# A change to a kernel

A Trainium2 kernel in raw Bass. Each change is traced through the code before it is run; then its result is given, and at the end why.

## The kernel

This version passes the check below.

~~~python
from contextlib import ExitStack
import concourse.bass as bass
from concourse import mybir
ALU = mybir.AluOpType
ACT = mybir.ActivationFunctionType
AX = mybir.AxisListType
F32 = mybir.dt.float32
F32R = mybir.dt.float32r
I32 = mybir.dt.int32
U32 = mybir.dt.uint32
P = 128
EPS = 1e-5
NONE, SR, TSR, NR, EMPTY = range(5)
ROUTES = 4
def build_cond_mlp(nc, x, cond, w1_nr, b1_nr, w2_nr, b2_nr, w1_tsr, b1_tsr, w2_tsr, b2_tsr,
                   w1_sr, b1_sr, w2_sr, b2_sr, w3_sr, b3_sr, gamma, beta, out):
    B, T, H = x.shape
    KT = H // P
    HT = w1_sr.shape[1] // P
    PER = 512 // T
    TT = PER * T // P
    ROWS = P // PER
    SLOTS = B // PER + ROUTES - 1
    NROWS = B * ROWS
    POOL_TT = TT - 1
    assert KT == 2 and HT == 4 and TT * ROWS == T and TT == 4 and B % PER == 0
    with ExitStack() as ctx:
        def sb(name, shape, dt=F32):
            return ctx.enter_context(nc.sbuf_tensor(name, shape, dt))
        def sem(name):
            return ctx.enter_context(nc.semaphore(name))
        w1_raw = sb("w1_raw", [P, KT, 2 * 512])
        w1_hi = sb("w1_hi", [P, KT, 2 * 512], F32R)
        w1_lo = sb("w1_lo", [P, KT, 2 * 512], F32R)
        w2_raw = sb("w2_raw", [P, HT, H])
        w2_hi = sb("w2_hi", [P, HT, H], F32R)
        w2_lo = sb("w2_lo", [P, HT, H], F32R)
        wf_raw = sb("wf_raw", [P, ROUTES - 1, KT, H])
        wf_hi = sb("wf_hi", [P, ROUTES * KT * H], F32R)
        wf_lo = sb("wf_lo", [P, ROUTES * KT * H], F32R)
        bias_rows = sb("bias_rows", [16, P])
        bias_cols = sb("bias_cols", [P, 16])
        bf_raw = sb("bf_raw", [2, ROUTES * H])
        bf_round = sb("bf_round", [2, ROUTES * H], F32R)
        bf_parts = sb("bf_parts", [P, ROUTES * H], F32R)
        minus_row = sb("minus_row", [2, 1])
        ones2 = sb("ones2", [P, P], F32R)
        gamma_b = sb("gamma_b", [P, H])
        beta_b = sb("beta_b", [P, H])
        ident = sb("ident", [P, P])
        half = sb("half", [P, TT])
        warm = sb("warm", [1, 1])
        warm_x = sb("warm_x", [P, 512], F32R)
        cond_col = sb("cond_col", [B, 1], I32)
        key = sb("key", [B, 1])
        route_id = sb("route_id", [B, ROUTES])
        own = sb("own", [B, ROUTES])
        before = sb("before", [B, ROUTES])
        tri = sb("tri", [B, B])
        ones_b = sb("ones_b", [B, B])
        steps_of = sb("steps_of", [B, ROUTES, PER])
        over = sb("over", [B, ROUTES, PER])
        over_before = sb("over_before", [B, ROUTES, PER])
        base = sb("base", [B, 1])
        rank_of = sb("rank_of", [B, ROUTES])
        rank = sb("rank", [B, 1])
        full = sb("full", [B, PER])
        passed = sb("passed", [B, PER])
        nth = sb("nth", [B, 1])
        in_place = sb("in_place", [B, 1])
        slot_id = sb("slot_id", [B, SLOTS])
        in_slot = sb("in_slot", [B, SLOTS])
        row_place = sb("row_place", [B, P])
        row_val = sb("row_val", [B, P])
        row_at = sb("row_at", [B, P])
        load_idx = sb("load_idx", [P, SLOTS], I32)
        store_idx = sb("store_idx", [P, SLOTS], I32)
        groups = sb("groups", [1, ROUTES])
        zeros = sb("zeros", [1, ROUTES])
        ends = sb("ends", [1, ROUTES])
        ended = sb("ended", [1, SLOTS, ROUTES])
        cls_f = sb("cls_f", [1, SLOTS])
        cls_tab = sb("cls_tab", [1, SLOTS], I32)
        xs = [sb(f"xs{s}", [P, TT, H]) for s in range(SLOTS)]
        x_hi = [sb(f"x_hi{p}", [P, KT, 512], F32R) for p in range(2)]
        x_lo = [sb(f"x_lo{p}", [P, KT, 512], F32R) for p in range(2)]
        h_hi = sb("h_hi", [P, HT, 512], F32R)
        h_lo = sb("h_lo", [P, HT, 512], F32R)
        f_hi = [sb(f"f_hi{p}", [P, KT, 512], F32R) for p in range(2)]
        f_lo = [sb(f"f_lo{p}", [P, KT, 512], F32R) for p in range(2)]
        stats = sb("stats", [P, TT, 6])
        diff, diff2, m2, mean_h = (sb(n, [P, TT]) for n in ("diff", "diff2", "m2", "mean_h"))
        neg_mean = sb("neg_mean", [P, SLOTS, TT])
        hvar = sb("hvar", [P, SLOTS, TT])
        rstd = sb("rstd", [P, SLOTS, TT])
        shift = sb("shift", [P, SLOTS, TT])
        def psum(name, banks):
            return ctx.enter_context(nc.psum_tensor(name, [P, banks, 512], F32))
        ps_x = psum("ps_x", KT)
        ps_a = [psum(f"ps_a{m}", 1) for m in range(2)]
        ps_b = psum("ps_b", 1)
        ps_f = psum("ps_f", 2)
        ps_z = psum("ps_z", 1)
        cond_in = sem("cond_in")
        w_in = [sem(f"w_in{i}") for i in range(7)]
        rows_in = sem("rows_in")
        bf_in = sem("bf_in")
        bcast_in = sem("bcast_in")
        consts = sem("consts")
        pool_step = sem("pool_step")
        zeroed = sem("zeroed")
        dve_step = sem("dve_step")
        own_done = sem("own_done")
        counts_ps = sem("counts_ps")
        place_done = sem("place_done")
        rows_ps = sem("rows_ps")
        load_idx_done = sem("load_idx_done")
        store_idx_done = sem("store_idx_done")
        tab_done = sem("tab_done")
        rows_t = sem("rows_t")
        bias_done = sem("bias_done")
        bf_rounded = sem("bf_rounded")
        bf_done = sem("bf_done")
        w_hi_done = sem("w_hi_done")
        wf_hi_done = sem("wf_hi_done")
        w_lo_done = sem("w_lo_done")
        wf_lo_done = sem("wf_lo_done")
        gamma_done = sem("gamma_done")
        x_loaded = [sem(f"x_loaded{s}") for s in range(SLOTS)]
        xT_ready = sem("xT_ready")
        x_hi_done = sem("x_hi_done")
        x_lo_done = sem("x_lo_done")
        mm_ready = sem("mm_ready")
        gelu_done = sem("gelu_done")
        low_done = sem("low_done")
        f_ready = sem("f_ready")
        y_done = sem("y_done")
        bn_done = sem("bn_done")
        agg_step = sem("agg_step")
        mv_done = sem("mv_done")
        rstd_step = sem("rstd_step")
        rstd_done = sem("rstd_done")
        z_done = sem("z_done")
        gam_pool, gam_dve = sem("gam_pool"), sem("gam_dve")
        o_pool, o_dve = sem("o_pool"), sem("o_dve")
        stored = [sem(f"stored{s}") for s in range(SLOTS)]
        CONSTS = 10
        WARM = 10
        EARLY = 3
        HID = 6
        SHORT, SHORT_STEP = (4, 6), (4, 2)
        def w_part(raw, src, hi, lo):
            return raw, src.rearrange("(k p) n -> p k n", p=P), hi, lo
        def w1_part(lo, hi, src):
            return w_part(w1_raw[:, :, lo:hi], src, w1_hi[:, :, lo:hi], w1_lo[:, :, lo:hi])
        def wf_part(n, route, src):
            cols = slice(route * KT * H, (route + 1) * KT * H)
            return w_part(wf_raw[:, n], src, wf_hi[:, cols].rearrange("p (k n) -> p k n", k=KT),
                          wf_lo[:, cols].rearrange("p (k n) -> p k n", k=KT))
        W_L1 = [w1_part(0, 512, w1_sr), w_part(w2_raw[:, :, :], w2_sr, w2_hi[:, :, :], w2_lo[:, :, :]),
                w1_part(512, 768, w1_tsr), w1_part(768, 1024, w1_nr)]
        W_F = [wf_part(0, SR, w3_sr), wf_part(1, TSR, w2_tsr), wf_part(2, NR, w2_nr)]
        L1_COL = {SR: 0, TSR: 512, NR: 768}
        L1_WAIT = {SR: 1, TSR: 3, NR: 4}
        def upto_x(g):
            return g + 2
        counts_pt = ps_a[0][0:B, 0, 0:ROUTES]
        ranks_pt = ps_a[0][0:B, 0, ROUTES:2 * ROUTES]
        rows_pt = ps_b[:, 0, 0:SLOTS]
        bias_pt = ps_a[1][:, 0, 0:16]
        block = ctx.enter_context(nc.Block())
        def spread(row, tiles):
            return row[:, :].rearrange("p (a h) -> p a h", a=1).broadcast_to([P, tiles, H])
        def load_classes(eng, name):
            regs = [eng.alloc_register(f"{name}{s}") for s in range(SLOTS)]
            eng.load(regs, cls_tab[0:1, 0:SLOTS])
            return [eng.snap(r, min_val=0, max_val=EMPTY) for r in regs]
        def pool_tiles(last_two):
            return 1 if last_two else POOL_TT
        def by_place(eng, cls, g, work):
            if g + 2 < SLOTS:
                with eng.If(cls[g + 2] < EMPTY):
                    work(g, False)
                with eng.Else():
                    work(g, True)
            else:
                work(g, True)
        @block.sync
        def _(sp):
            sp.dma_start(cond_col[:, :], cond.rearrange("(b a) -> b a", a=1)).then_inc(cond_in, 16)
            for i in (0, 1):
                sp.dma_start(W_L1[i][0], W_L1[i][1]).then_inc(w_in[i], 16)
            sp.dma_start(W_F[0][0], W_F[0][1]).then_inc(w_in[4], 16)
            sp.wait_ge(zeroed, 2)
            for r, b in ((SR, b3_sr), (TSR, b2_tsr), (NR, b2_nr)):
                sp.dma_start(bf_raw[:, r * H:(r + 1) * H], b.rearrange("(a n) -> a n", a=1).broadcast_to([2, H])
                             ).then_inc(bf_in, 16)
            for dst, b in ((gamma_b, gamma), (beta_b, beta)):
                sp.dma_start(dst[:, :], b.rearrange("(a n) -> a n", a=1).broadcast_to([P, H])
                             ).then_inc(bcast_in, 16)
            sp.wait_ge(x_loaded[0], 16)
            for i in (2, 3):
                sp.dma_start(W_L1[i][0], W_L1[i][1]).then_inc(w_in[i], 16)
            for i in (1, 2):
                sp.dma_start(W_F[i][0], W_F[i][1]).then_inc(w_in[4 + i], 16)
            sp.wait_ge(tab_done, 1)
            cls = load_classes(sp, "sp_cls")
            for s in range(SLOTS):
                with sp.If(cls[s] < EMPTY):
                    sp.wait_ge(stored[s], 16)
                with sp.Else():
                    pass
        @block.gpsimd
        def _(pool):
            nc.gpsimd.iota(route_id[:, :], [[-1, ROUTES]], base=NR, channel_multiplier=0,
                           allow_small_or_imprecise_dtypes=True).then_inc(consts, 1)
            nc.gpsimd.memset(ones_b[:, :], 1.0).then_inc(consts, 1)
            nc.gpsimd.memset(tri[:, :], 1.0).then_inc(pool_step, 1)
            nc.gpsimd.memset(bias_rows[:, :], 0.0).then_inc(zeroed, 1)
            pool.wait_ge(pool_step, 1)
            nc.gpsimd.affine_select(out=tri[:, :], in_=tri[:, :], compare_op=ALU.is_ge, fill=0.0,
                                    base=-1, pattern=[[1, B]], channel_multiplier=-1).then_inc(consts, 1)
            nc.gpsimd.iota(steps_of[:, :, :], [[0, ROUTES], [PER, PER]], base=0, channel_multiplier=0,
                           allow_small_or_imprecise_dtypes=True).then_inc(consts, 1)
            nc.gpsimd.iota(full[:, :], [[PER, PER]], base=PER, channel_multiplier=0,
                           allow_small_or_imprecise_dtypes=True).then_inc(consts, 1)
            nc.gpsimd.iota(slot_id[:, :], [[1, SLOTS]], base=0, channel_multiplier=0,
                           allow_small_or_imprecise_dtypes=True).then_inc(consts, 1)
            nc.gpsimd.iota(row_place[:, :], [[1, PER], [0, ROWS]], base=0, channel_multiplier=0,
                           allow_small_or_imprecise_dtypes=True).then_inc(consts, 1)
            nc.gpsimd.iota(row_val[:, :], [[0, PER], [1, ROWS]], base=-NROWS, channel_multiplier=ROWS,
                           allow_small_or_imprecise_dtypes=True).then_inc(consts, 1)
            nc.gpsimd.iota(minus_row[:, :], [[0, 1]], base=0, channel_multiplier=-1,
                           allow_small_or_imprecise_dtypes=True).then_inc(consts, 1)
            nc.gpsimd.memset(ident[:, :], 0.0).then_inc(pool_step, 1)
            pool.wait_ge(pool_step, 2)
            nc.gpsimd.affine_select(out=ident[:, :], in_=ident[:, :], compare_op=ALU.not_equal, fill=1.0,
                                    base=0, pattern=[[-1, P]], channel_multiplier=1).then_inc(consts, 1)
            nc.gpsimd.memset(bf_raw[:, :], 0.0).then_inc(zeroed, 1)
            nc.gpsimd.memset(half[:, :], -0.5).then_inc(pool_step, 1)
            x_rows = x.rearrange("b (q t) h -> (b q) (t h)", t=TT)
            out_rows = out.rearrange("b (q t) h -> (b q) (t h)", t=TT)
            def gather(s):
                nc.gpsimd.indirect_dma_start(
                    out=xs[s][:, :, :].rearrange("p t h -> p (t h)"), out_offset=None, in_=x_rows,
                    in_offset=bass.IndirectOffsetOnAxis(ap=load_idx[:, s:s + 1], axis=0)
                ).then_inc(x_loaded[s], 16)
            pool.wait_ge(load_idx_done, 1)
            for s in range(EARLY):
                gather(s)
            none = slice(NONE * KT * H, (NONE + 1) * KT * H)
            for w in (wf_hi, wf_lo):
                nc.gpsimd.memset(w[:, none].bitcast(F32), 0.0).then_inc(wf_lo_done, 1)
            for i, (raw, _, hi, lo) in enumerate(W_F):
                pool.wait_ge(wf_hi_done, i + 1)
                nc.gpsimd.tensor_tensor(lo.rearrange("p k n -> p (k n)"), raw.rearrange("p k n -> p (k n)"),
                                        hi.bitcast(F32).rearrange("p k n -> p (k n)"), ALU.subtract
                                        ).then_inc(wf_lo_done, 1)
            for s in range(EARLY, SLOTS):
                gather(s)
            pool.wait_ge(bcast_in, 16 * 2)
            nc.gpsimd.tensor_scalar(gamma_b[:, :], gamma_b[:, :], float(H) ** 0.5, None, ALU.mult
                                    ).then_inc(gamma_done, 1)
            pool.wait_ge(gamma_done, 1)
            pool.wait_ge(pool_step, 3)
            pool.wait_ge(tab_done, 1)
            cls = load_classes(pool, "pool_cls")
            last_row = pool.alloc_register("last_row")
            pool.reg_mov(last_row, NROWS - 1)
            def gamma_beta(g, last_two):
                n = pool_tiles(last_two)
                tiles = xs[g][:, 0:n, :]
                pool.wait_ge(z_done, TT * g + (2 if last_two else TT))
                nc.gpsimd.tensor_tensor(tiles, tiles, spread(gamma_b, n), ALU.mult).then_inc(gam_pool, 1)
                pool.wait_ge(gam_pool, g + 1)
                nc.gpsimd.tensor_tensor(tiles, tiles, spread(beta_b, n), ALU.add).then_inc(o_pool, 1)
            for g in range(SLOTS + 1):
                if g < SLOTS:
                    with pool.If(cls[g] < EMPTY):
                        pool.wait_ge(mv_done, g + 1)
                        nc.gpsimd.tensor_tensor(rstd[:, g, :], hvar[:, g, :], half[:, :], ALU.pow
                                                ).then_inc(rstd_step, 1)
                        pool.wait_ge(rstd_step, g + 1)
                        nc.gpsimd.tensor_tensor(shift[:, g, :], rstd[:, g, :], neg_mean[:, g, :], ALU.mult
                                                ).then_inc(rstd_done, 1)
                if g > 0:
                    with pool.If(cls[g - 1] < EMPTY):
                        by_place(pool, cls, g - 1, gamma_beta)
                        if g == 1:
                            pool.wait_ge(store_idx_done, 1)
                        pool.wait_ge(o_pool, g)
                        pool.wait_ge(o_dve, 2 * g)
                        nc.gpsimd.indirect_dma_start(
                            out=out_rows,
                            out_offset=bass.IndirectOffsetOnAxis(ap=store_idx[:, g - 1:g], axis=0),
                            in_=xs[g - 1][:, :, :].rearrange("p t h -> p (t h)"), in_offset=None,
                            bounds_check=last_row, oob_is_err=False).then_inc(stored[g - 1], 16)
                    with pool.Else():
                        pass
        @block.scalar
        def _(act):
            act.wait_ge(zeroed, 1)
            for row, b in ((4 * SR, b1_sr), (4 * TSR, b1_tsr), (4 * NR, b1_nr), (14, b2_sr)):
                n = b.shape[0] // P
                act.dma_start(bias_rows[row:row + n, :], b.rearrange("(m p) -> m p", p=P)).then_inc(rows_in, 16)
            act.wait_ge(consts, CONSTS)
            nc.scalar.activation(warm[:, :], ident[0:1, 0:1], ACT.Gelu)
            def w_high(i):
                act.wait_ge(w_in[i], 16)
                nc.scalar.activation(W_L1[i][2], W_L1[i][0], ACT.Copy).then_inc(w_hi_done, 1)
            def wf_high(i):
                act.wait_ge(w_in[4 + i], 16)
                nc.scalar.activation(W_F[i][2], W_F[i][0], ACT.Copy).then_inc(wf_hi_done, 1)
            def other_routes():
                for i in (2, 3):
                    w_high(i)
                for i in (1, 2):
                    wf_high(i)
            def x_high(g):
                act.wait_ge(xT_ready, upto_x(g))
                nc.scalar.activation(x_hi[g % 2][:, :, :], ps_x[:, :, :], ACT.Copy).then_inc(x_hi_done, 1)
            def gelu(bank, hi, bias, nth, count):
                act.wait_ge(mm_ready, nth)
                nc.scalar.activation(hi, bank, ACT.Gelu, bias=bias)
                nc.scalar.activation(bank, bank, ACT.Gelu, bias=bias).then_inc(gelu_done, count)
            def normed(g, last_two):
                for t in (TT - 1, *range(TT - 1)):
                    dst = xs[g][:, t, :]
                    if t == TT - 1:
                        dst = ps_z[:, 0, 0:H]
                    elif last_two and t > 0:
                        dst = ps_x[:, g % 2, (t - 1) * H:t * H]
                    nc.scalar.activation(dst, xs[g][:, t, :], ACT.Identity, bias=shift[:, g, t:t + 1],
                                         scale=rstd[:, g, t:t + 1]).then_inc(z_done, 1)
            w_high(0)
            w_high(1)
            wf_high(0)
            act.wait_ge(bf_in, 16 * 3)
            nc.scalar.activation(bf_round[:, :], bf_raw[:, :], ACT.Copy).then_inc(bf_rounded, 1)
            for kt in range(KT):
                act.wait_ge(xT_ready, kt + 1)
                nc.scalar.activation(x_hi[0][:, kt, :], ps_x[:, kt, :], ACT.Copy).then_inc(x_hi_done, 1)
            act.wait_ge(bias_done, 1)
            act.wait_ge(tab_done, 1)
            cls = load_classes(act, "act_cls")
            def next_x(s):
                if s + 1 < SLOTS:
                    with act.If(cls[s + 1] < EMPTY):
                        x_high(s + 1)
                    with act.Else():
                        pass
            for s in range(SLOTS + 2):
                if s > 0:
                    next_x(s)
                if s < SLOTS:
                    f = f_hi[s % 2]
                    with act.If(cls[s] < TSR):
                        bias_at = act.snap(cls[s].with_bounds(max_val=SR) * 4)
                        banks = (ps_a[0], ps_a[1], ps_b, ps_a[0])
                        for m in range(HT):
                            gelu(banks[m][:, 0, :], h_hi[:, m, :], bias_cols[:, bass.ds(bias_at + m, 1)],
                                 HID * s + m + 1, 1)
                            if s == 0 and m == 0:
                                next_x(0)
                        if s == 0:
                            other_routes()
                    with act.Else():
                        with act.If(cls[s] < EMPTY):
                            if s == 0:
                                other_routes()
                            bias_at = act.snap(cls[s].with_bounds(max_val=NR) * 4)
                            for m in range(2):
                                gelu(ps_a[m][:, 0, :], f[:, m, :], bias_cols[:, bass.ds(bias_at + m, 1)],
                                     HID * s + SHORT[m], SHORT_STEP[m])
                                if s == 0 and m == 0:
                                    next_x(0)
                        with act.Else():
                            pass
                if s >= 2:
                    g = s - 2
                    with act.If(cls[g] < EMPTY):
                        act.wait_ge(rstd_done, g + 1)
                        if g > 0:
                            act.wait_ge(o_dve, 2 * g)
                        by_place(act, cls, g, normed)
                    with act.Else():
                        pass
                if s < SLOTS:
                    with act.If(cls[s] < TSR):
                        for m, bank in ((0, ps_a[1]), (1, ps_b)):
                            gelu(bank[:, 0, :], f[:, m, :], bias_cols[:, 14 + m:15 + m], HID * s + HT + m + 1, 1)
        @block.vector
        def _(dve):
            step = [0]
            def chain(ins):
                step[0] += 1
                ins.then_inc(dve_step, 1)
                dve.wait_ge(dve_step, step[0])
            nc.vector.memset(zeros[:, :], 0.0)
            nc.vector.memset(bf_parts[:, :].bitcast(F32), 0.0)
            nc.vector.memset(ones2[:, :].bitcast(F32), 1.0)
            nc.vector.memset(warm_x[:, :].bitcast(F32), 1.0)
            dve.wait_ge(cond_in, 16)
            chain(nc.vector.tensor_scalar(key[:, :], cond_col[:, :].bitcast(U32), float(NR), None, ALU.min))
            dve.wait_ge(consts, CONSTS)
            nc.vector.tensor_scalar(own[:, :], route_id[:, :], key[:, 0:1], None, ALU.is_equal
                                    ).then_inc(own_done, 1)
            nc.vector.tensor_scalar(before[:, :], route_id[:, :], key[:, 0:1], None, ALU.is_gt)
            dve.wait_ge(own_done, 1)
            dve.wait_ge(counts_ps, 1)
            nc.vector.tensor_tensor(rank_of[:, :], ranks_pt, own[:, :], ALU.mult).then_inc(dve_step, 1)
            nc.vector.tensor_tensor(
                over[:, :, :], counts_pt.rearrange("b (r a) -> b r a", a=1).broadcast_to([B, ROUTES, PER]),
                steps_of[:, :, :], ALU.is_gt).then_inc(dve_step, 1)
            step[0] += 2
            dve.wait_ge(dve_step, step[0] - 1)
            nc.vector.tensor_reduce(rank[:, :], rank_of[:, :], AX.X, ALU.add).then_inc(dve_step, 1)
            dve.wait_ge(dve_step, step[0])
            nc.vector.tensor_tensor(
                over_before[:, :, :], over[:, :, :],
                before[:, :].rearrange("b (r a) -> b r a", a=1).broadcast_to([B, ROUTES, PER]), ALU.mult
            ).then_inc(dve_step, 1)
            step[0] += 2
            dve.wait_ge(dve_step, step[0] - 1)
            nc.vector.tensor_scalar(passed[:, :], full[:, :], rank[:, 0:1], None, ALU.is_le).then_inc(dve_step, 1)
            dve.wait_ge(dve_step, step[0])
            nc.vector.tensor_reduce(base[:, :], over_before[:, :, :], AX.XY, ALU.add).then_inc(dve_step, 1)
            step[0] += 2
            dve.wait_ge(dve_step, step[0] - 1)
            chain(nc.vector.tensor_reduce(nth[:, :], passed[:, :], AX.X, ALU.add))
            chain(nc.vector.scalar_tensor_tensor(out=in_place[:, :], in0=nth[:, :], scalar=-float(PER),
                                                 in1=rank[:, :], op0=ALU.mult, op1=ALU.add))
            nc.vector.tensor_scalar(in_slot[:, :], slot_id[:, :], base[:, 0:1], nth[:, 0:1],
                                    ALU.subtract, ALU.is_equal).then_inc(place_done, 1)
            nc.vector.scalar_tensor_tensor(out=row_at[:, :], in0=row_place[:, :], scalar=in_place[:, 0:1],
                                           in1=row_val[:, :], op0=ALU.is_equal, op1=ALU.mult
                                           ).then_inc(place_done, 1)
            chain(nc.vector.tensor_reduce(groups[:, :], over[0:1, :, :], AX.X, ALU.add))
            chain(nc.vector.tensor_tensor_scan(ends[:, :], groups[:, :], zeros[:, :], 0.0, ALU.add, ALU.add))
            dve.wait_ge(rows_ps, 1)
            nc.vector.tensor_scalar(load_idx[:, :], rows_pt, float(NROWS), float(NROWS - 1), ALU.add, ALU.min
                                    ).then_inc(load_idx_done, 1)
            nc.vector.tensor_scalar(store_idx[:, :], rows_pt, float(NROWS), None, ALU.add
                                    ).then_inc(store_idx_done, 1)
            for r in range(ROUTES):
                nc.vector.tensor_scalar(ended[:, :, r], slot_id[0:1, :], ends[:, r:r + 1], None, ALU.is_ge
                                        ).then_inc(dve_step, 1)
            step[0] += ROUTES
            dve.wait_ge(dve_step, step[0])
            chain(nc.vector.tensor_reduce(cls_f[:, :], ended[:, :, :], AX.X, ALU.add))
            nc.vector.tensor_copy(cls_tab[:, :], cls_f[:, :]).then_inc(tab_done, 1)
            dve.wait_ge(rows_t, 1)
            nc.vector.tensor_copy(bias_cols[:, :], bias_pt).then_inc(bias_done, 1)
            def w_low(i):
                dve.wait_ge(w_hi_done, i + 1)
                nc.vector.tensor_tensor(W_L1[i][3], W_L1[i][0], W_L1[i][2].bitcast(F32), ALU.subtract
                                        ).then_inc(w_lo_done, 1)
            def x_low(g):
                dve.wait_ge(x_hi_done, upto_x(g))
                nc.vector.tensor_tensor(x_lo[g % 2][:, :, :], ps_x[:, :, :], x_hi[g % 2][:, :, :].bitcast(F32),
                                        ALU.subtract).then_inc(x_lo_done, 1)
            def low(bank, hi, lo, nth, count):
                dve.wait_ge(gelu_done, nth)
                nc.vector.tensor_tensor(lo, bank, hi.bitcast(F32), ALU.subtract).then_inc(low_done, count)
            def y_and_moments(g):
                dve.wait_ge(f_ready, 2 * g + 2)
                nc.vector.tensor_tensor(xs[g][:, :, :], ps_f[:, :, :].rearrange("p b (t h) -> p (b t) h", t=2),
                                        xs[g][:, :, :], ALU.add).then_inc(y_done, 1)
                dve.wait_ge(y_done, g + 1)
                for t in range(TT):
                    nc.vector.bn_stats(stats[:, t, :], xs[g][:, t, :]).then_inc(bn_done, 1)
                mean_e, m2_e, mean_o, m2_o = (stats[:, :, c] for c in (1, 2, 4, 5))
                dve.wait_ge(bn_done, TT * g + TT)
                nc.vector.tensor_tensor(diff[:, :], mean_e, mean_o, ALU.subtract).then_inc(agg_step, 1)
                nc.vector.tensor_tensor(m2[:, :], m2_e, m2_o, ALU.add).then_inc(agg_step, 1)
                nc.vector.tensor_scalar(mean_h[:, :], mean_e, -0.5, None, ALU.mult).then_inc(agg_step, 1)
                dve.wait_ge(agg_step, 4 * g + 1)
                nc.vector.scalar_tensor_tensor(out=diff2[:, :], in0=diff[:, :], scalar=H / 4.0, in1=diff[:, :],
                                               op0=ALU.mult, op1=ALU.mult).then_inc(agg_step, 1)
                dve.wait_ge(agg_step, 4 * g + 3)
                nc.vector.scalar_tensor_tensor(out=neg_mean[:, g, :], in0=mean_o, scalar=-0.5, in1=mean_h[:, :],
                                               op0=ALU.mult, op1=ALU.add)
                dve.wait_ge(agg_step, 4 * g + 4)
                nc.vector.scalar_tensor_tensor(out=hvar[:, g, :], in0=m2[:, :], scalar=H * EPS, in1=diff2[:, :],
                                               op0=ALU.add, op1=ALU.add).then_inc(mv_done, 1)
            def gamma_beta(g, last_two):
                tile, count = ps_z[:, 0, 0:H], 1 if last_two else 2
                dve.wait_ge(z_done, TT * g + 1)
                nc.vector.tensor_tensor(tile, tile, gamma_b[:, :], ALU.mult).then_inc(gam_dve, count)
                dve.wait_ge(gam_dve, 2 * g + count)
                nc.vector.tensor_tensor(xs[g][:, TT - 1, :], tile, beta_b[:, :], ALU.add).then_inc(o_dve, count)
                if last_two:
                    two = ps_x[:, g % 2, :].rearrange("p (t h) -> p t h", t=2)
                    dve.wait_ge(z_done, TT * g + TT)
                    nc.vector.tensor_tensor(two, two, spread(gamma_b, 2), ALU.mult).then_inc(gam_dve, 1)
                    dve.wait_ge(gam_dve, 2 * g + 2)
                    nc.vector.tensor_tensor(xs[g][:, 1:3, :], two, spread(beta_b, 2), ALU.add).then_inc(o_dve, 1)
            w_low(0)
            dve.wait_ge(bf_rounded, 1)
            nc.vector.scalar_tensor_tensor(out=bf_parts[0:2, :], in0=bf_round[:, :].bitcast(F32),
                                           scalar=minus_row[:, 0:1], in1=bf_raw[:, :], op0=ALU.mult, op1=ALU.add
                                           ).then_inc(bf_done, 1)
            for kt in range(KT):
                dve.wait_ge(x_hi_done, kt + 1)
                nc.vector.tensor_tensor(x_lo[0][:, kt, :], ps_x[:, kt, :], x_hi[0][:, kt, :].bitcast(F32),
                                        ALU.subtract).then_inc(x_lo_done, 1)
            w_low(1)
            dve.wait_ge(tab_done, 1)
            cls = load_classes(dve, "dve_cls")
            def next_x(s):
                if s + 1 < SLOTS:
                    with dve.If(cls[s + 1] < EMPTY):
                        x_low(s + 1)
                    with dve.Else():
                        pass
            for s in range(SLOTS + 2):
                if s > 0:
                    next_x(s)
                if s < SLOTS:
                    f, f_l = f_hi[s % 2], f_lo[s % 2]
                    with dve.If(cls[s] < TSR):
                        banks = (ps_a[0], ps_a[1], ps_b, ps_a[0])
                        for m in range(HT):
                            low(banks[m][:, 0, :], h_hi[:, m, :], h_lo[:, m, :], HID * s + m + 1, 1)
                            if s == 0 and m == 0:
                                next_x(0)
                        if s == 0:
                            w_low(2)
                            w_low(3)
                    with dve.Else():
                        with dve.If(cls[s] < EMPTY):
                            if s == 0:
                                w_low(2)
                                w_low(3)
                            for m in range(2):
                                low(ps_a[m][:, 0, :], f[:, m, :], f_l[:, m, :], HID * s + SHORT[m], SHORT_STEP[m])
                                if s == 0 and m == 0:
                                    next_x(0)
                        with dve.Else():
                            pass
                if 1 <= s <= SLOTS:
                    with dve.If(cls[s - 1] < EMPTY):
                        y_and_moments(s - 1)
                if s >= 2:
                    with dve.If(cls[s - 2] < EMPTY):
                        if s == 2:
                            dve.wait_ge(gamma_done, 1)
                        by_place(dve, cls, s - 2, gamma_beta)
                    with dve.Else():
                        pass
                if s < SLOTS:
                    with dve.If(cls[s] < TSR):
                        for m, bank in ((0, ps_a[1]), (1, ps_b)):
                            low(bank[:, 0, :], f[:, m, :], f_l[:, m, :], HID * s + HT + m + 1, 1)
        @block.tensor
        def _(pe):
            pe.wait_ge(consts, CONSTS)
            pe.wait_ge(own_done, 1)
            nc.tensor.matmul(counts_pt, ones_b[:, :], own[:, :], start=True, stop=True)
            nc.tensor.matmul(ranks_pt, tri[:, :], own[:, :], start=True, stop=True).then_inc(counts_ps, 1)
            pe.wait_ge(place_done, 2)
            nc.tensor.matmul(rows_pt, row_at[:, :], in_slot[:, :], start=True, stop=True).then_inc(rows_ps, 1)
            pe.wait_ge(rows_in, 16 * 4)
            nc.tensor.transpose(bias_pt, bias_rows[:, :], ident[0:16, 0:16]).then_inc(rows_t, 1)
            def transpose_x(g):
                pe.wait_ge(x_loaded[g], 16)
                for kt in range(KT):
                    for t in range(TT):
                        mm = nc.tensor.transpose(ps_x[:, kt, t * P:(t + 1) * P],
                                                 xs[g][:, t, kt * P:(kt + 1) * P], ident[:, :])
                    if g == 0 or kt == KT - 1:
                        mm.then_inc(xT_ready, 1)
            def next_x(g):
                if g + 1 < SLOTS:
                    with pe.If(cls[g + 1] < EMPTY):
                        pe.wait_ge(x_lo_done, upto_x(g))
                        transpose_x(g + 1)
                    with pe.Else():
                        pass
            def layer1(route, m, g, bank, count):
                cols = slice(L1_COL[route] + m * P, L1_COL[route] + (m + 1) * P)
                xh, xl, dst = x_hi[g % 2], x_lo[g % 2], bank[:, 0, :]
                for kt in range(KT):
                    if g == 0:
                        pe.wait_ge(x_lo_done, kt + 1)
                    nc.tensor.matmul(dst, w1_lo[:, kt, cols], xh[:, kt, :], start=(kt == 0), stop=False)
                    nc.tensor.matmul(dst, w1_hi[:, kt, cols], xl[:, kt, :], start=False, stop=False)
                    mm = nc.tensor.matmul(dst, w1_hi[:, kt, cols], xh[:, kt, :], start=False, stop=(kt == KT - 1))
                mm.then_inc(mm_ready, count)
            def long_first(g):
                pe.wait_ge(w_lo_done, L1_WAIT[SR])
                if g > 0:
                    pe.wait_ge(low_done, HID * (g - 1) + 4)
                layer1(SR, 0, g, ps_a[0], 1)
                if g == 0:
                    next_x(0)
                else:
                    pe.wait_ge(low_done, HID * (g - 1) + 5)
                layer1(SR, 1, g, ps_a[1], 1)
                if g > 0:
                    pe.wait_ge(low_done, HID * (g - 1) + 6)
                else:
                    pe.wait_ge(store_idx_done, 1)
                layer1(SR, 2, g, ps_b, 1)
                pe.wait_ge(low_done, HID * g + 1)
                layer1(SR, 3, g, ps_a[0], 1)
            def short_first(route, g):
                pe.wait_ge(w_lo_done, L1_WAIT[route])
                for m in range(2):
                    if g > 0:
                        pe.wait_ge(low_done, HID * (g - 1) + SHORT[m])
                    layer1(route, m, g, ps_a[m], SHORT_STEP[m])
                    if g == 0 and m == 0:
                        next_x(0)
            def last_layer(g):
                if g == 0:
                    pe.wait_ge(wf_lo_done, 2 + len(W_F))
                    pe.wait_ge(bf_done, 1)
                pe.wait_ge(low_done, HID * g + HID)
                if g > 0:
                    pe.wait_ge(y_done, g)
                f_at = pe.snap(cls[g].with_bounds(max_val=NR) * (KT * H))
                b_at = pe.snap(cls[g].with_bounds(max_val=NR) * H)
                fh, fl = f_hi[g % 2], f_lo[g % 2]
                bias = bf_parts[:, bass.ds(b_at, H)].rearrange("p (a h) -> p a h", a=1).broadcast_to([P, 2, H])
                for b in range(2):
                    nc.tensor.matmul(ps_f[:, b, :].rearrange("p (t h) -> p t h", t=2), ones2[:, :], bias,
                                     start=True, stop=False)
                    for t in range(2):
                        dst = ps_f[:, b, t * H:(t + 1) * H]
                        toks = slice((2 * b + t) * P, (2 * b + t + 1) * P)
                        for kt in range(KT):
                            w_hi = wf_hi[:, bass.ds(f_at + kt * H, H)]
                            w_lo = wf_lo[:, bass.ds(f_at + kt * H, H)]
                            last = t == 1 and kt == KT - 1
                            nc.tensor.matmul(dst, fl[:, kt, toks], w_hi, start=False, stop=False)
                            nc.tensor.matmul(dst, fh[:, kt, toks], w_lo, start=False, stop=False)
                            mm = nc.tensor.matmul(dst, fh[:, kt, toks], w_hi, start=False, stop=last)
                    mm.then_inc(f_ready, 1)
            def long_second(g):
                pe.wait_ge(w_lo_done, 2)
                for m, bank in ((0, ps_a[1]), (1, ps_b)):
                    dst = bank[:, 0, :]
                    cols = slice(m * P, (m + 1) * P)
                    pe.wait_ge(low_done, HID * g + 2 + m)
                    for kt in range(HT):
                        if m == 0 and kt >= 2:
                            pe.wait_ge(low_done, HID * g + kt + 1)
                        nc.tensor.matmul(dst, w2_lo[:, kt, cols], h_hi[:, kt, :], start=(kt == 0), stop=False)
                        nc.tensor.matmul(dst, w2_hi[:, kt, cols], h_lo[:, kt, :], start=False, stop=False)
                        mm = nc.tensor.matmul(dst, w2_hi[:, kt, cols], h_hi[:, kt, :], start=False,
                                              stop=(kt == HT - 1))
                    mm.then_inc(mm_ready, 1)
            for i in range(WARM):
                nc.tensor.matmul(ps_f[:, 0, :], ones2[:, :], warm_x[:, :], start=True, stop=True)
            transpose_x(0)
            pe.wait_ge(bias_done, 1)
            pe.wait_ge(tab_done, 1)
            cls = load_classes(pe, "pe_cls")
            for s in range(SLOTS + 1):
                if s < SLOTS:
                    with pe.If(cls[s] < EMPTY):
                        if s > 0:
                            pe.wait_ge(x_lo_done, upto_x(s))
                            next_x(s)
                        with pe.If(cls[s] < TSR):
                            long_first(s)
                        with pe.Else():
                            with pe.If(cls[s] < NR):
                                short_first(TSR, s)
                            with pe.Else():
                                short_first(NR, s)
                if s > 0:
                    with pe.If(cls[s - 1] < EMPTY):
                        last_layer(s - 1)
                if s < SLOTS:
                    with pe.If(cls[s] < TSR):
                        long_second(s)
INPUTS = ["x", "itok_B_0_2"] + ["L0_cond_" + n for n in (
    "w1_nr", "b1_nr", "w2_nr", "b2_nr", "w1_tsr", "b1_tsr", "w2_tsr", "b2_tsr",
    "w1_sr", "b1_sr", "w2_sr", "b2_sr", "w3_sr", "b3_sr", "gamma", "beta")]
def kernel(**inputs):
    import numpy as np
    import concourse.bacc as bacc
    from concourse.bass_utils import run_bass_kernel_spmd
    nc = bacc.Bacc("TRN2", target_bir_lowering=False, num_devices=1)
    arrays, args = {}, []
    for name in INPUTS:
        a = np.ascontiguousarray(inputs[name])
        arrays[f"{name}_dram"] = a
        args.append(nc.dram_tensor(f"{name}_dram", a.shape, mybir.dt.from_np(a.dtype), kind="ExternalInput").ap())
    args.append(nc.dram_tensor("out_dram", inputs["x"].shape, F32, kind="ExternalOutput").ap())
    build_cond_mlp(nc, *args)
    result = run_bass_kernel_spmd(nc, [arrays], core_ids=[0])
    return result.results[0]["out_dram"]
~~~

## The check

Each version is built for the chip and then run in the instruction-level simulator with its race detector on. The run must end, and the outputs must be finite and agree with the reference within bounds. A version can fail by a data race, a semaphore race, a deadlock, NaN or inf, wrong values, a read of memory that it has not written, or a refusal by the build. The simulator fills memory that was never written with NaN and refuses most reads of bytes that still belong to an earlier tile.

## Change 1, to the kernel above

~~~diff
--- before.py
+++ after.py
@@ -47,6 +47,7 @@
         ones2 = sb("ones2", [P, P], F32R)
         gamma_b = sb("gamma_b", [P, H])
         beta_b = sb("beta_b", [P, H])
+        beta_rows = sb("beta_rows", [P, TT, H])
         ident = sb("ident", [P, P])
         half = sb("half", [P, TT])
         warm = sb("warm", [1, 1])
@@ -126,6 +127,8 @@
         w_lo_done = sem("w_lo_done")
         wf_lo_done = sem("wf_lo_done")
         gamma_done = sem("gamma_done")
+        beta_done = sem("beta_done")
+        beta_out = sem("beta_out")
         x_loaded = [sem(f"x_loaded{s}") for s in range(SLOTS)]
         xT_ready = sem("xT_ready")
         x_hi_done = sem("x_hi_done")
@@ -141,7 +144,6 @@
         rstd_step = sem("rstd_step")
         rstd_done = sem("rstd_done")
         z_done = sem("z_done")
-        gam_pool, gam_dve = sem("gam_pool"), sem("gam_dve")
         o_pool, o_dve = sem("o_pool"), sem("o_dve")
         stored = [sem(f"stored{s}") for s in range(SLOTS)]
         CONSTS = 10
@@ -176,7 +178,7 @@
             eng.load(regs, cls_tab[0:1, 0:SLOTS])
             return [eng.snap(r, min_val=0, max_val=EMPTY) for r in regs]
         def pool_tiles(last_two):
-            return 1 if last_two else POOL_TT
+            return 1 if last_two else TT
         def by_place(eng, cls, g, work):
             if g + 2 < SLOTS:
                 with eng.If(cls[g + 2] < EMPTY):
@@ -203,6 +205,12 @@
                 sp.dma_start(W_L1[i][0], W_L1[i][1]).then_inc(w_in[i], 16)
             for i in (1, 2):
                 sp.dma_start(W_F[i][0], W_F[i][1]).then_inc(w_in[4 + i], 16)
+            sp.wait_ge(beta_done, 1)
+            sp.wait_ge(w_in[6], 16)
+            sp.dma_start(out.rearrange("(j b) (q t) h -> (b q) j (t h)", b=PER, t=TT),
+                         beta_rows[:, :, :].rearrange("p (j t) h -> p j (t h)", j=1
+                                                      ).broadcast_to([P, B // PER, TT * H])
+                         ).then_inc(beta_out, 16)
             sp.wait_ge(tab_done, 1)
             cls = load_classes(sp, "sp_cls")
             for s in range(SLOTS):
@@ -271,9 +279,9 @@
                 n = pool_tiles(last_two)
                 tiles = xs[g][:, 0:n, :]
                 pool.wait_ge(z_done, TT * g + (2 if last_two else TT))
-                nc.gpsimd.tensor_tensor(tiles, tiles, spread(gamma_b, n), ALU.mult).then_inc(gam_pool, 1)
-                pool.wait_ge(gam_pool, g + 1)
-                nc.gpsimd.tensor_tensor(tiles, tiles, spread(beta_b, n), ALU.add).then_inc(o_pool, 1)
+                nc.gpsimd.tensor_tensor(tiles, tiles, spread(gamma_b, n), ALU.mult).then_inc(o_pool, 1)
+                if last_two:
+                    pool.wait_ge(o_dve, 2 * (g + 1))
             for g in range(SLOTS + 1):
                 if g < SLOTS:
                     with pool.If(cls[g] < EMPTY):
@@ -288,13 +296,14 @@
                         by_place(pool, cls, g - 1, gamma_beta)
                         if g == 1:
                             pool.wait_ge(store_idx_done, 1)
+                            pool.wait_ge(beta_out, 16)
                         pool.wait_ge(o_pool, g)
-                        pool.wait_ge(o_dve, 2 * g)
                         nc.gpsimd.indirect_dma_start(
                             out=out_rows,
                             out_offset=bass.IndirectOffsetOnAxis(ap=store_idx[:, g - 1:g], axis=0),
                             in_=xs[g - 1][:, :, :].rearrange("p t h -> p (t h)"), in_offset=None,
-                            bounds_check=last_row, oob_is_err=False).then_inc(stored[g - 1], 16)
+                            bounds_check=last_row, oob_is_err=False, compute_op=ALU.add
+                            ).then_inc(stored[g - 1], 16)
                     with pool.Else():
                         pass
         @block.scalar
@@ -326,8 +335,8 @@
             def normed(g, last_two):
                 for t in (TT - 1, *range(TT - 1)):
                     dst = xs[g][:, t, :]
-                    if t == TT - 1:
-                        dst = ps_z[:, 0, 0:H]
+                    if last_two and t == TT - 1:
+                        dst = ps_z[:, 0, (g % 2) * H:(g % 2 + 1) * H]
                     elif last_two and t > 0:
                         dst = ps_x[:, g % 2, (t - 1) * H:t * H]
                     nc.scalar.activation(dst, xs[g][:, t, :], ACT.Identity, bias=shift[:, g, t:t + 1],
@@ -335,6 +344,8 @@
             w_high(0)
             w_high(1)
             wf_high(0)
+            act.wait_ge(bcast_in, 16 * 2)
+            nc.scalar.activation(beta_rows[:, :, :], spread(beta_b, TT), ACT.Copy).then_inc(beta_done, 1)
             act.wait_ge(bf_in, 16 * 3)
             nc.scalar.activation(bf_round[:, :], bf_raw[:, :], ACT.Copy).then_inc(bf_rounded, 1)
             for kt in range(KT):
@@ -380,8 +391,6 @@
                     g = s - 2
                     with act.If(cls[g] < EMPTY):
                         act.wait_ge(rstd_done, g + 1)
-                        if g > 0:
-                            act.wait_ge(o_dve, 2 * g)
                         by_place(act, cls, g, normed)
                     with act.Else():
                         pass
@@ -483,18 +492,16 @@
                 dve.wait_ge(agg_step, 4 * g + 4)
                 nc.vector.scalar_tensor_tensor(out=hvar[:, g, :], in0=m2[:, :], scalar=H * EPS, in1=diff2[:, :],
                                                op0=ALU.add, op1=ALU.add).then_inc(mv_done, 1)
-            def gamma_beta(g, last_two):
-                tile, count = ps_z[:, 0, 0:H], 1 if last_two else 2
+            def times_gamma(g, last_two):
+                if not last_two:
+                    dve.sem_inc(o_dve, 2)
+                    return
                 dve.wait_ge(z_done, TT * g + 1)
-                nc.vector.tensor_tensor(tile, tile, gamma_b[:, :], ALU.mult).then_inc(gam_dve, count)
-                dve.wait_ge(gam_dve, 2 * g + count)
-                nc.vector.tensor_tensor(xs[g][:, TT - 1, :], tile, beta_b[:, :], ALU.add).then_inc(o_dve, count)
-                if last_two:
-                    two = ps_x[:, g % 2, :].rearrange("p (t h) -> p t h", t=2)
-                    dve.wait_ge(z_done, TT * g + TT)
-                    nc.vector.tensor_tensor(two, two, spread(gamma_b, 2), ALU.mult).then_inc(gam_dve, 1)
-                    dve.wait_ge(gam_dve, 2 * g + 2)
-                    nc.vector.tensor_tensor(xs[g][:, 1:3, :], two, spread(beta_b, 2), ALU.add).then_inc(o_dve, 1)
+                nc.vector.tensor_tensor(xs[g][:, TT - 1, :], ps_z[:, 0, (g % 2) * H:(g % 2 + 1) * H],
+                                        gamma_b[:, :], ALU.mult).then_inc(o_dve, 1)
+                dve.wait_ge(z_done, TT * g + TT)
+                nc.vector.tensor_tensor(xs[g][:, 1:3, :], ps_x[:, g % 2, :].rearrange("p (t h) -> p t h", t=2),
+                                        spread(gamma_b, 2), ALU.mult).then_inc(o_dve, 1)
             w_low(0)
             dve.wait_ge(bf_rounded, 1)
             nc.vector.scalar_tensor_tensor(out=bf_parts[0:2, :], in0=bf_round[:, :].bitcast(F32),
@@ -545,7 +552,7 @@
                     with dve.If(cls[s - 2] < EMPTY):
                         if s == 2:
                             dve.wait_ge(gamma_done, 1)
-                        by_place(dve, cls, s - 2, gamma_beta)
+                        by_place(dve, cls, s - 2, times_gamma)
                     with dve.Else():
                         pass
                 if s < SLOTS:
~~~

### Trace

1. The hunks in order.
   - SBUF: `beta_rows` is new, `[P, TT, H]` fp32, 4096 bytes per partition.
   - Semaphores: `beta_done` and `beta_out` come in, `gam_pool` and `gam_dve` go out.
   - `pool_tiles`: 4 instead of 3 when not `last_two`.
   - SP: waits on `beta_done` and `w_in[6]`, then a DMA of `beta_rows` over all of `out`.
   - Pool: `gamma_beta` loses the beta add. The `o_dve` wait moves under `last_two`. `beta_out` is waited for at g == 1. The scatter gets `compute_op=ALU.add`.
   - ACT: `normed` uses `ps_z` only for `last_two`, at half `g % 2`. `beta_rows` is written. The wait `o_dve >= 2*g` is removed.
   - DVE: `times_gamma` replaces `gamma_beta`, with a `sem_inc` of 2 in the ordinary case.

2. Space and names. The large SBUF tensors sum to about 127 KiB with the small ones, plus 4 KiB per slot and the new 4 KiB. `B` is not printed, so no exact total can be formed; seven slots would give about 159 KiB against 208 KiB. PSUM stays at 2+2+1+2+1 = 8 banks. Every use of `gam_pool` and `gam_dve` is removed with its declaration, and the semaphore count does not change.

3. Who writes `beta_rows` before the DMA reads it? ACT waits `bcast_in >= 32`, copies `spread(beta_b, TT)`, shape `[128,4,256]`, and increments `beta_done` on completion. SP waits for that. The input is a stride-0 broadcast, which a source may be. `beta_b` is no longer read by Pool.

4. Can the new waits form a cycle? SP issues `w_in[0]`, `w_in[1]`, `w_in[4]` and both bcast DMAs before it waits on `beta_done`. Of SP's DMAs ACT needs only those before the copy. SP's `x_loaded[0]` wait hangs on Pool's gather, which hangs on `load_idx_done`, from DVE and PE placement work that needs nothing from ACT's later stream. SP issues W_F[2] itself before `w_in[6]`. There is no cycle.

5. The output DMA's shapes. `out` as `(j b) (q t) h -> (b q) j (t h)` has a q step of 4H and a b step of T*H = ROWS*4H, so (b q) merges to 128 rows. The destination is `[128, B/PER, 1024]`, and so is the source after its broadcast. Each destination element is named once. The j range covers B, so all of `out` holds beta.

6. The accumulate. The Trainium skill's DMA page allows per-element accumulate from GpSimd and warns that indices must be unique within one DMA and that no other access may touch the bytes meanwhile. Every real row has one place in one slot. Empty places have `rows_pt` = 0, hence index NROWS, above `last_row` = NROWS-1, and are dropped. Pool waits `beta_out >= 16` before the first scatter, and later scatters follow in its stream. Slots name disjoint rows. The sum is beta + normalised*gamma, the same value as before.

7. Ordinary slot, say g = 0 with slot 2 in use. ACT writes `xs[0]` tiles 3,0,1,2 in place; `z_done` reaches 4. Pool waits for 4, multiplies all four tiles, increments `o_pool` to 1 and waits for it. DVE only adds 2 to `o_dve` and touches no tile. Does Pool still need `o_dve` here? No: `xs[0]` has no DVE writer in this case, and the bn reads precede `mv_done`, `rstd_done` and the ACT writes.

8. `o_dve` counts. With N slots in use, DVE adds 2 for each g < N-2, then 1+1 for N-2 and 1+1 for N-1. Pool waits 2(N-1), then 2N. All additions come from DVE; the sequencer's ones are issued before the engine's ones, so an early `sem_inc` cannot stand in for a missing multiply. With N = 5 the values are 2,4,6 from `sem_inc`, then 7,8 and 9,10; the waits are 8 and 10. Each is met by the proper multiply.

9. `last_two` data. DVE waits `z_done >= 4g+1`, reads the `ps_z` half and writes `xs[g]` tile 3. It waits for 4g+4, reads `ps_x` bank g%2 and writes tiles 1 and 2. Pool works on tile 0 after 4g+2. The scatter follows Pool's waits on `o_dve` and `o_pool`. Each operation has one PSUM input at most, and its output is in SBUF.

10. Now the removed ACT wait. It held `normed(g)` until DVE had finished with slot g-1. For N = 5, slots 3 and 4 are both `last_two`. ACT for slot 3 writes `ps_z` columns 256..511, and for slot 4 columns 0..255. The bytes are disjoint, but both halves are in the one 2 KiB bank of `ps_z`, on all 128 partitions. Slot 3 uses `ps_x` bank 1 and slot 4 bank 0, which differ.

11. Does anything order DVE's read of `ps_z` for slot 3 before ACT's write for slot 4? DVE at s = 5 runs `y_and_moments(4)`, which raises `mv_done` to 5, and only then `times_gamma(3)`. Pool at g = 4 waits `mv_done >= 5`, does pow and multiply, and raises `rstd_done` to 5 before it calls `gamma_beta(3)`, where the `o_dve` wait sits. ACT at s = 6 waits only `rstd_done >= 5`, then writes `ps_z`. That chain leaves DVE before the read, so the read and the write are unordered.

12. How serious is this? The Trainium skill's PSUM page says that ScalarE and VectorE on one bank and quadrant at once raise a collision even at disjoint columns, and that guarding must go by bank. In time the two are close: DVE starts the read just after `mv_done`, while ACT starts after two short Pool operations. The intervals may or may not overlap in one simulated run.

13. Other effects of that removal. `ps_x` bank g%2 before `normed(3)`: its last reader is `x_low(4)`, which DVE ran before `y_and_moments(3)`, hence before `rstd_done`. Slot 5 is empty or absent, so no transpose writes there. This part is ordered.

14. Weighing. The broadcast store, the accumulate, the counts and the shapes hold together. The one fault is the `ps_z` bank, shared by ACT's write for the last slot and DVE's read for the one before, with no semaphore between them. It needs two used slots at the end, and whether it is met depends on conflicts being judged by bank rather than by bytes. The forecast is a PSUM bank conflict between ACT and DVE on `ps_z`, with a pass left possible if only byte overlap counts.

Verdict before the run: it fails with a data race (chance of passing: 46 in 100).

### Result

The version failed with a data race.

~~~text
PsumBankConflict: PSUM bank conflict (core 0): Activation WRITE(ps_z) and the earlier DVE READ(ps_z) both use PSUM bank 7, partitions 0-31, and nothing orders them: the earlier instruction is DVE instruction #169 and engine Activation is only synchronized with DVE instructions through #168.
Prior Instruction I-2293 : DVE TensorTensor wait:S[z_done]>=29 out=[dt.float32@xs7_set+768:[[1024, 128], [1, 256]]] in=[dt.float32@ps_z_set+256:[[512, 128], [1, 256]], dt.float32@gamma_b_set:[[256, 128], [1, 256]]] op=AluOpType.mult  update:S[o_dve]++1
Current Instruction I-1542 : ACT Activation out=[dt.float32@ps_z_set:[[512, 128], [1, 256]]] in=[dt.float32@xs8_set+768:[[1024, 128], [1, 256]], dt.float32@shift_set+35:[[44, 128], [1, 1]], dt.float32@rstd_set+35:[[44, 128], [1, 1]], 0] func=ActivationFunctionType.Identity  update:S[z_done]++1
~~~

## Trying a fix

Step 11 found it. `z_done` >= 29 is 4*7+1, so DVE #169 reads `ps_z` for slot 7; ACT's `xs8`, with `shift` offset 35 = 4*8+3, is slot 8, both in bank 7. `normed` needs `o_dve` >= 2*g again, under `last_two` only.

~~~diff
--- before.py
+++ after.py
@@ -334,4 +334,6 @@
                 nc.scalar.activation(bank, bank, ACT.Gelu, bias=bias).then_inc(gelu_done, count)
             def normed(g, last_two):
+                if last_two and g > 0:
+                    act.wait_ge(o_dve, 2 * g)
                 for t in (TT - 1, *range(TT - 1)):
                     dst = xs[g][:, t, :]
~~~

For slot 8, ACT now waits for `o_dve` >= 16: seven `sem_inc` calls give 14 and slot 7's two multiplies give 16, so the `ps_z` read is finished. No cycle arises, since those multiplies need only slot 7's `z_done`. For slot 7 the wait is 14, met without ACT's later work. Later increments follow the counted ones. The remaining risk is a hidden fault in the final accumulating scatters or in how mixed sequencer and engine increments are judged; it looks small. Chance of passing: 90 in 100.

The patched version passed the check.

The run bears out the forecast and confirms the order; the patched version was not run on a chip. The patch cures the fault and gives up the overlap of `normed(8)` with DVE's multiplies for slot 7. The first multiply, at 15, would free `ps_z`, so 16 orders slightly more than needed, as does the wait for slot 7. "need only slot 7's `z_done`" is false: in DVE's stream they also follow `y_and_moments(8)`, whose inputs precede ACT's new wait.

## Why change 1 failed

The rule comes from the message and, in the Trainium skill, the PSUM page: ScalarE and VectorE are kept apart by bank × quadrant, since disjoint columns of one bank still collide. Before the change, `act.wait_ge(o_dve, 2 * g)` held every `normed(g)` with g > 0 until DVE had finished slot g-1, so one shared `ps_z` region was safe.

The result on a chip could be wrong. By the page, overlapping accesses raise `PSUM_COLLISION` and the reader mostly gets wrong data. Whether they overlap in time there was not measured.

The trace in hindsight. The forecast before the first run was right. Steps 10 and 11 decided it and hold: both `ps_z` halves lie in one bank, and the `mv_done` to `rstd_done` chain leaves DVE before the read. For the real slots 7 and 8 the chain is the same, with `mv_done` and `rstd_done` at 9. Step 7 is false in saying that `xs[0]` has no DVE writer: `y_and_moments(0)` writes it, but before its bn reads and so before `mv_done`, and its conclusion stands.

Step 2 took "seven slots" as an example. The stride 44 of `shift_set` gives SLOTS = 11, so its sum becomes 127 + 44 + 4 = 175 KiB, still under 208. The message settles the doubts of steps 12 and 14: the checker judged by bank and by missing order. The patched version passed with the broadcast store, the accumulate and the unguarded ordinary slots left in place.

To carry over. When a wait is dropped because two slots now use different halves of a PSUM tensor, check whether the accesses share a bank and a 32-partition quadrant, and follow each remaining semaphore to see whether it leaves the other engine before or after its access, be that a read or a write.
